# A change to a kernel

A Trainium2 kernel in Tile. Each change is traced through the code before it is run; then its result is given, and at the end why.

## The reference

~~~python
import numpy as np
import jax
import jax.numpy as jnp
def _softmax(x, axis=-1):
    return jax.nn.softmax(x, axis=axis)
def _gelu(x):
    return jax.nn.gelu(x, approximate=True)
def _silu(x):
    return jax.nn.silu(x)
def _sigmoid(x):
    return jax.nn.sigmoid(x)
def _layernorm(x, axis=-1, eps=1e-05):
    m = jnp.mean(x, axis=axis, keepdims=True)
    v = jnp.var(x, axis=axis, keepdims=True)
    return (x - m) / jnp.sqrt(v + eps)
def _scatter_add(tgt, idx, src, axis=0):
    return tgt.at[idx].add(src)
def _segment_sum(src, seg, n):
    return jax.ops.segment_sum(src, seg, n)
kernel_name = 'mk_xattn_seq_d1_seqx_r2_e184a8'
def setup_inputs(seed: int=0):
    np.random.seed(seed)
    _w = jnp.asarray
    def _rec_inputs():
        import jax
        import jax.numpy as jnp
        _rk = jax.random.key(seed)
        x = -0.0001108 + 0.9999 * jax.random.normal(jax.random.fold_in(_rk, 1), (2, 2048, 640), jnp.float32)
        _lenS = 2048 - jax.random.randint(jax.random.fold_in(_rk, 7), (2,), 0, max(1, 2048 // 4) + 1, jnp.int32)
        _lenS2 = 154 - jax.random.randint(jax.random.fold_in(_rk, 8), (2,), 0, max(1, 154 // 4) + 1, jnp.int32)
        _ctx_2048P = jax.random.normal(jax.random.fold_in(_rk, 11), (2, 16, 1024), jnp.float32)
        _ctx_2048c = jax.random.dirichlet(jax.random.fold_in(_rk, 511), 0.3 * jnp.ones((16,), jnp.float32), (2, 154))
        _ctx_2048t = jnp.einsum('bsk,bkd->bsd', _ctx_2048c, _ctx_2048P)
        _ctx_2048t = _ctx_2048t * jax.lax.rsqrt(jnp.mean(jnp.square(_ctx_2048t)) + 1e-12) * 0.953939
        ctx_2048 = -0.000395056 + 1.00006 * (_ctx_2048t + 0.3 * jax.random.normal(jax.random.fold_in(_rk, 611), (2, 154, 1024), jnp.float32))
        return (x, ctx_2048)
    x, ctx_2048 = _rec_inputs()
    def _L0_xattn_setup():
        import jax, jax.numpy as jnp
        import numpy as np
        NUM_HEADS = 20
        TEXT_LEN = 77
        IP_SCALE = 1.0
        def _attend(q, k, v, sm_scale):
            scores = jnp.einsum('bhsd,bhld->bhsl', q, k) * sm_scale
            probs = jax.nn.softmax(scores, axis=-1)
            return jnp.einsum('bhsl,bhld->bhsd', probs, v)
        def _split_heads(x, h):
            b, s, c = x.shape
            return x.reshape(b, s, h, c // h).transpose(0, 2, 1, 3)
        def _merge_heads(x):
            b, h, s, d = x.shape
            return x.transpose(0, 2, 1, 3).reshape(b, s, h * d)
        key = jax.random.key(seed)
        ks = jax.random.split(key, 8)
        B, S, C, CC, L = (8, 2048, 640, 1024, TEXT_LEN + 4)
        sd_q = 1.0 / np.sqrt(C)
        sd_kv = 1.0 / np.sqrt(CC)
        return {'hidden_states': jax.random.normal(ks[0], (B, S, C), jnp.float32), 'encoder_hidden_states': jax.random.normal(ks[1], (B, L, CC), jnp.float32), 'Wq': jax.random.normal(ks[2], (C, C), jnp.float32) * sd_q, 'Wk': jax.random.normal(ks[3], (C, CC), jnp.float32) * sd_kv, 'Wv': jax.random.normal(ks[4], (C, CC), jnp.float32) * sd_kv, 'Wk_ip': jax.random.normal(ks[5], (C, CC), jnp.float32) * sd_kv, 'Wv_ip': jax.random.normal(ks[6], (C, CC), jnp.float32) * sd_kv, 'Wo': jax.random.normal(ks[7], (C, C), jnp.float32) * sd_q, 'bo': jnp.zeros((C,), jnp.float32)}
    _L0_xattn_all = _L0_xattn_setup()
    _L0_xattn_in = {k: v for k, v in _L0_xattn_all.items() if k in ('Wq', 'Wk', 'Wv', 'Wk_ip', 'Wv_ip', 'Wo', 'bo')}
    del _L0_xattn_all
    return {'x': x, 'ctx_2048': ctx_2048, 'L0_xattn_Wq': _L0_xattn_in['Wq'], 'L0_xattn_Wk': _L0_xattn_in['Wk'], 'L0_xattn_Wv': _L0_xattn_in['Wv'], 'L0_xattn_Wk_ip': _L0_xattn_in['Wk_ip'], 'L0_xattn_Wv_ip': _L0_xattn_in['Wv_ip'], 'L0_xattn_Wo': _L0_xattn_in['Wo'], 'L0_xattn_bo': _L0_xattn_in['bo']}
def reference(x, ctx_2048, L0_xattn_Wq, L0_xattn_Wk, L0_xattn_Wv, L0_xattn_Wk_ip, L0_xattn_Wv_ip, L0_xattn_Wo, L0_xattn_bo):
    import jax
    import jax.numpy as jnp
    def _L0_xattn_ref(hidden_states, encoder_hidden_states, Wq, Wk, Wv, Wk_ip, Wv_ip, Wo, bo):
        import jax, jax.numpy as jnp
        import numpy as np
        NUM_HEADS = 20
        TEXT_LEN = 77
        IP_SCALE = 1.0
        def _attend(q, k, v, sm_scale):
            scores = jnp.einsum('bhsd,bhld->bhsl', q, k) * sm_scale
            probs = jax.nn.softmax(scores, axis=-1)
            return jnp.einsum('bhsl,bhld->bhsd', probs, v)
        def _split_heads(x, h):
            b, s, c = x.shape
            return x.reshape(b, s, h, c // h).transpose(0, 2, 1, 3)
        def _merge_heads(x):
            b, h, s, d = x.shape
            return x.transpose(0, 2, 1, 3).reshape(b, s, h * d)
        residual = hidden_states
        B, S, C = hidden_states.shape
        H = NUM_HEADS
        D = C // H
        sm_scale = 1.0 / jnp.sqrt(jnp.asarray(D, hidden_states.dtype))
        text = encoder_hidden_states[:, :TEXT_LEN, :]
        ip = encoder_hidden_states[:, TEXT_LEN:, :]
        q = _split_heads(hidden_states @ Wq.T, H)
        k = _split_heads(text @ Wk.T, H)
        v = _split_heads(text @ Wv.T, H)
        out_text = _merge_heads(_attend(q, k, v, sm_scale))
        k_ip = _split_heads(ip @ Wk_ip.T, H)
        v_ip = _split_heads(ip @ Wv_ip.T, H)
        out_ip = _merge_heads(_attend(q, k_ip, v_ip, sm_scale))
        out = out_text + IP_SCALE * out_ip
        out = out @ Wo.T + bo
        return out + residual
    x = _L0_xattn_ref(x, ctx_2048, L0_xattn_Wq, L0_xattn_Wk, L0_xattn_Wv, L0_xattn_Wk_ip, L0_xattn_Wv_ip, L0_xattn_Wo, L0_xattn_bo)
    return x
_drawn_inputs = setup_inputs
def setup_inputs(seed=0):
    import zlib
    import numpy as np
    out = dict(_drawn_inputs(seed))
    spreads = {'L0_xattn_bo': (0.0, 0.1)}
    factors = {}
    for name, (base, spread) in spreads.items():
        noise = np.random.default_rng([zlib.crc32(name.encode()), seed]).standard_normal(out[name].shape)
        drawn = base * np.exp(spread * noise) if base else spread * noise
        out[name] = jnp.asarray(drawn.astype(out[name].dtype))
    for name, factor in factors.items():
        out[name] = (out[name] * factor).astype(out[name].dtype)
    return out
~~~

## The kernel

This version passes the check below.

~~~python
from contextlib import ExitStack
import concourse.bass as bass
import concourse.tile as tile
from concourse import mybir
from concourse.bass import ds, ts
from concourse._compat import with_exitstack
F32 = mybir.dt.float32
AF = mybir.ActivationFunctionType
ALU = mybir.AluOpType
AX = mybir.AxisListType
B, S, C, CC, LT = 2, 2048, 640, 1024, 154
H, D, TEXT = 20, 32, 77
IP = LT - TEXT
@with_exitstack
def kernel_body(
    ctx: ExitStack,
    tc: tile.TileContext,
    xT: bass.AP,
    ctxT: bass.AP,
    WqT: bass.AP,
    WkT: bass.AP,
    WkipT: bass.AP,
    WvT: bass.AP,
    WvipT: bass.AP,
    WoT: bass.AP,
    bo: bass.AP,
    outT: bass.AP,
):
    nc = tc.nc
    P = 128
    NC = C // P
    NCC = CC // P
    G = P // D
    TB = 512
    NH = 2
    BLK = NH * TB
    NT = BLK // P
    NBLK = B * S // BLK
    GROUPS = ((0, 3), (3, 3), (6, 2))
    L = TEXT
    assert TEXT == IP
    NK = (2 * L + D - 1) // D
    LP = NK * D
    SCALE = 1.0 / float(D) ** 0.5
    NM = NBLK * NC
    NV = NBLK * NH * NC
    OPEN = 4
    LEAD = (2, 1)
    FETCH = 3
    const = ctx.enter_context(tc.tile_pool(name="const", bufs=1))
    qpool = ctx.enter_context(tc.tile_pool(name="qpool", bufs=5))
    small = ctx.enter_context(tc.tile_pool(name="small", bufs=4))
    opool = ctx.enter_context(tc.tile_pool(name="opool", bufs=2))
    rpool = ctx.enter_context(tc.tile_pool(name="rpool", bufs=4))
    psum = ctx.enter_context(tc.tile_pool(name="psum", bufs=1, space=bass.MemoryType.PSUM))
    banks = [psum.tile([P, TB], F32, name=f"bank_{n}") for n in range(2 * G)]
    LOW, HIGH = banks[:G], banks[G:]
    turn = []
    def turn_to(half, n=G):
        turn[:] = half[:1] if n == 1 else (half[: min(n, G) - 1] + half[-1:]) * 2
    def bank():
        return turn.pop(0)
    wq = const.tile([P, NC, C], F32, name="wq")
    bo_sb = const.tile([P, NC], F32, name="bo_sb")
    kT = const.tile([P, NC, B, 2, L], F32, name="kT")
    v4 = const.tile([P, NC, G, NK, D], F32, name="v4")
    xs = [const.tile([P, NC, BLK], F32, name=f"x_{n}") for n in range(2)]
    aTs = [const.tile([P, NC, BLK], F32, name=f"aT_{n}") for n in range(2)]
    tT = const.tile([P, NT, G, NK, D], F32, name="tT")
    wide = [const.tile([P, 3, G, LP], F32, name=f"pb3_{n}") for n in range(3)]
    narrow = const.tile([P, 2, G, LP], F32, name="pb2")
    for t in wide + [narrow]:
        nc.gpsimd.memset(t[:, :, :, 2 * L :], 0.0)
    vTs = [const.tile([P, B, LP], F32, name=f"vT_{n}") for n in range(2)]
    vS = const.tile([P, NC, B, LP], F32, name="vS")
    for t in vTs:
        nc.gpsimd.memset(t[:, :, 2 * L :], 0.0)
    wo_ct = const.tile([P, NC * C], F32, name="wo_ct")
    wo = wo_ct.rearrange("p (k o) -> p k o", k=NC)
    cT = wo_ct[:, : NCC * B * LT].rearrange("p (k b t l) -> p k b t l", k=NCC, b=B, t=2)
    wslots = [aTs[1][:, n, :].rearrange("p (k o) -> p k o", k=NCC) for n in range(NC)]
    ctx.enter_context(tc.manual_schedule())
    def block_of(m):
        j, c = divmod(m, NC)
        return j, c, j * BLK // S
    wlist = [
        (src, c) for c in range(NC) for src in (WkT, WkipT, WvT, WvipT)
    ]
    loaded = []
    def load_w():
        n = len(loaded)
        if n < len(wlist):
            src, c = wlist[n]
            w = wslots[n % len(wslots)]
            nc.sync.dma_start(
                out=w, in_=src[:, ts(c, P)].rearrange("(k p) o -> p k o", p=P)
            )
            loaded.append(w)
    def project_kv(n, t):
        out = bank()[:, : B * L].rearrange("p (b l) -> p b l", b=B)
        for k in range(NCC):
            nc.tensor.matmul(
                out, loaded[n][:, k, :], cT[:, k, :, t, :], start=(k == 0), stop=(k == NCC - 1)
            )
        load_w()
        return out
    def project_k(c, t):
        nc.scalar.copy(kT[:, c, :, t, :], project_kv(4 * c + t, t))
    def project_v(c, t):
        nc.scalar.copy(vTs[c % 2][:, :, ds(t * L, L)], project_kv(4 * c + 2 + t, t))
    def square_v(c):
        nc.vector.transpose(
            vS[:, c].rearrange("p b l -> p (b l)"),
            vTs[c % 2].rearrange("p b l -> p (b l)"),
        )
    def spread_v(c, b):
        for g in range(G):
            for r in range(G):
                nc.sync.dma_start(
                    out=v4[r * D : (r + 1) * D, c, g].rearrange("p k d -> p (k d)"),
                    in_=vS[g * D : (g + 1) * D, c, b],
                )
    slices = []
    def load_x():
        if slices:
            j, h, k = slices.pop(0)
            nc.sync.dma_start(
                out=xs[j % 2][:, k, ts(h, TB)], in_=xT[ts(k, P), ds(j * BLK + h * TB, TB)]
            )
    qTs = {}
    def queries(m, h):
        if m >= NM:
            return
        j, c, _ = block_of(m)
        pq = bank()
        for k in range(NC):
            nc.tensor.matmul(
                pq,
                wq[:, k, ts(c, P)],
                xs[j % 2][:, k, ts(h, TB)],
                start=(k == 0),
                stop=(k == NC - 1),
            )
        qT = qpool.tile([P, TB], F32, tag="qT", name=f"qT_{m}_{h}")
        nc.scalar.copy(qT, pq)
        qTs[(m, h)] = qT
    def pb_of(m, s):
        return narrow if s == 2 else wide[(2 * m + s) % 3]
    def keys_of(m, s):
        return pb_of(m, s)[:, :, :, : 2 * L]
    def rows_of(m, s):
        return keys_of(m, s).rearrange("p n g (t l) -> p (n g) t l", l=L)
    def scores(m, s, ps):
        _, c, b = block_of(m)
        first, n = GROUPS[s]
        for t in range(n):
            h, st = divmod(first + t, TB // P)
            for g in range(G):
                nc.tensor.matmul(
                    ps[g][:, ts(t, 2 * L)],
                    qTs[(m, h)][g * D : (g + 1) * D, ts(st, P)],
                    kT[g * D : (g + 1) * D, c, b].rearrange("p t l -> p (t l)"),
                    start=True,
                    stop=True,
                )
    def take(m, s, ps):
        n = GROUPS[s][1]
        for g in range(G):
            nc.scalar.copy(
                keys_of(m, s)[:, :, g], ps[g][:, : n * 2 * L].rearrange("p (n l) -> p n l", n=n)
            )
    def maxima(m, s):
        n = GROUPS[s][1] * G
        mx = small.tile([P, n, 2], F32, tag=f"mx{n}", name=f"mx_{m}_{s}")
        nc.vector.tensor_reduce(mx, rows_of(m, s), AX.X, ALU.max)
        nc.gpsimd.tensor_tensor(
            rows_of(m, s), rows_of(m, s), mx.unsqueeze(3).to_broadcast([P, n, 2, L]), ALU.subtract
        )
    def exponential(m, s):
        e = keys_of(m, s).rearrange("p n g l -> p (n g) l")
        nc.scalar.activation(e, e, AF.Exp, scale=SCALE)
    rdens = {}
    def sums(m, s):
        n = GROUPS[s][1] * G
        den = small.tile([P, n, 2], F32, tag=f"den{n}", name=f"den_{m}_{s}")
        nc.vector.tensor_reduce(den, rows_of(m, s), AX.X, ALU.add)
        rden = small.tile([P, n, 2], F32, tag=f"rden{n}", name=f"rden_{m}_{s}")
        nc.vector.reciprocal(rden, den)
        rdens[s] = rden
    def normalise(m, s):
        n = GROUPS[s][1] * G
        nc.gpsimd.tensor_tensor(
            rows_of(m, s), rows_of(m, s), rdens[s].unsqueeze(3).to_broadcast([P, n, 2, L]), ALU.mult
        )
    def soften(m, s):
        exponential(m, s)
        sums(m, s)
        normalise(m, s)
    def transpose(m, s):
        first, n = GROUPS[s]
        nc.vector.transpose(
            tT[:, first : first + n].rearrange("p n g k s -> p (n g k s)"),
            pb_of(m, s).rearrange("p n g l -> p (n g l)"),
        )
    def attend(m, pa):
        c = block_of(m)[1]
        for k in range(NK):
            for r in range(G):
                rows = slice(r * D, (r + 1) * D)
                for g in range(G):
                    nc.tensor.matmul(
                        pa[r][g * D : (g + 1) * D, : NT * D],
                        v4[rows, c, g, k, :],
                        tT[rows, :, g, k, :],
                        start=(k == 0),
                        stop=(k == NK - 1),
                    )
    def take_attention(m, pa):
        j, c, _ = block_of(m)
        rows = aTs[j % 2][:, c, :].rearrange("p (n r s) -> p r n s", n=NT, r=G)
        for r in range(G):
            nc.scalar.copy(rows[:, r], pa[r][:, : NT * D].rearrange("p (n s) -> p n s", n=NT))
    class Out:
        def __init__(self, v):
            self.v = v
            self.j, r = divmod(v, NH * NC)
            self.h, self.o = divmod(r, NC)
            self.tok = ds(self.j * BLK + self.h * TB, TB)
            self.res = self.po = None
            self.k = 0
        def fetch(self):
            if self.res is None:
                self.res = rpool.tile([P, TB], F32, tag="res", name=f"res_{self.v}")
                nc.sync.dma_start(out=self.res, in_=xT[ts(self.o, P), self.tok])
        def step(self):
            if self.po is None:
                self.po = bank()
            nc.tensor.matmul(
                self.po,
                wo[:, self.k, ts(self.o, P)],
                aTs[self.j % 2][:, self.k, ts(self.h, TB)],
                start=(self.k == 0),
                stop=(self.k == NC - 1),
            )
            self.k += 1
        def store(self):
            ot = opool.tile([P, TB], F32, tag="ot", name=f"ot_{self.v}")
            nc.vector.scalar_tensor_tensor(
                ot, self.po, bo_sb[:, self.o : self.o + 1], self.res, ALU.add, ALU.add
            )
            nc.sync.dma_start(out=outT[ts(self.o, P), self.tok], in_=ot)
    outs = [Out(v) for v in range(NV)]
    opened, finished = [], []
    attended = [0] * NBLK
    def fill(n, most=OPEN):
        while n > 0:
            o = next((o for o in opened if o.k < attended[o.j]), None)
            if o is None:
                v = len(finished) + len(opened)
                if v == NV or len(opened) == most or attended[outs[v].j] == 0:
                    return
                outs[v].fetch()
                opened.append(outs[v])
                continue
            o.step()
            n -= 1
            if o.k == NC:
                opened.remove(o)
                finished.append(o)
    stored = []
    def flush():
        for o in finished[len(stored) :]:
            o.store()
            stored.append(o)
            for o in outs[len(stored) : len(stored) + FETCH]:
                o.fetch()
    def load_wq(lo, hi):
        nc.sync.dma_start(
            out=wq[:, :, lo * P : hi * P],
            in_=WqT[:, lo * P : hi * P].rearrange("(k p) o -> p k o", p=P),
        )
    for k in range(NC):
        nc.scalar.dma_start(out=wq[:, k, :P], in_=WqT[ts(k, P), :P])
    for h in range(NH):
        for k in range(NC):
            nc.sync.dma_start(out=xs[0][:, k, ts(h, TB)], in_=xT[ts(k, P), ts(h, TB)])
    load_wq(1, 2)
    half = NCC // 2
    for k in (0, half):
        nc.sync.dma_start(
            out=wo_ct[:, ds(k * B * LT, half * B * LT)].rearrange("p (k n) -> p k n", k=half),
            in_=ctxT[ds(k * P, half * P), :].rearrange("(k p) n -> p k n", p=P),
        )
        load_w()
    load_wq(2, 3)
    load_w()
    load_w()
    load_w()
    load_wq(3, NC)
    nc.sync.dma_start(out=bo_sb, in_=bo.rearrange("(c p) -> p c", p=P))
    turn_to(HIGH)
    for m, h in ((0, 0), (0, 1), (1, 0)):
        queries(m, h)
    turn_to(HIGH, NH)
    for t in range(2):
        project_k(0, t)
    def plan(m):
        q = [lambda h=h: queries(m + LEAD[h], h) for h in range(NH)]
        out = lambda: fill(NC)
        if m < NC:
            v = [lambda t=t: project_v(m, t) for t in range(2)]
            k = [lambda t=t: project_k(m + 1, t) for t in range(2) if m + 1 < NC]
            return q[:1] + v, k + q[1:]
        if m == NM - 1:
            return [out], [out] + [lambda: fill(NC - 1)] * OPEN
        if m == NM - 2:
            return [out], [out, q[1]]
        if m % NC == 0:
            return q, [out] * 2
        return [out, q[0]], [out, q[1]]
    def is_late(m):
        return m in (NC, NM - 1) or (m > NC and m % NC == 1)
    for m in range(NM + 1):
        j, c, _ = block_of(m)
        new = m < NM
        old = m >= 1
        after1, after2 = plan(m) if new else ([], [])
        flush()
        if new:
            for g, half in ((0, LOW), (1, HIGH)):
                scores(m, g, half)
            for g, half in ((0, LOW), (1, HIGH)):
                take(m, g, half)
        turn_to(LOW, len(after1))
        ahead = len(after1)
        if ahead > 1 and 2 < m < NM - 2 and c > 0:
            ahead -= 1
        short = new and (len(after1) == 1 or m == 0)
        late = is_late(m)
        if old and not late:
            transpose(m - 1, 2)
        if new:
            maxima(m, 0)
        if late:
            transpose(m - 1, 1)
        if new and not short:
            maxima(m, 1)
        if late:
            transpose(m - 1, 2)
        if c == 1 and j + 1 < NBLK:
            slices.extend((j + 1, h, k) for h in range(NH) for k in range(NC))
        for work in after1[:ahead]:
            work()
            load_x()
        flush()
        if new:
            if short:
                maxima(m, 1)
            else:
                soften(m, 0)
        for work in after1[ahead:]:
            work()
            load_x()
        flush()
        if m < NC:
            square_v(m)
            spread_v(m, 0)
        if new:
            scores(m, 2, HIGH)
        if old:
            attend(m - 1, LOW)
        if new:
            take(m, 2, HIGH)
            maxima(m, 2)
            if short:
                soften(m, 0)
                if old:
                    take_attention(m - 1, LOW)
            soften(m, 1)
        if old:
            if not short:
                take_attention(m - 1, LOW)
            attended[(m - 1) // NC] += 1
            if (m - 1) // NC == NBLK // B - 1:
                spread_v((m - 1) % NC, 1)
        turn_to(HIGH, len(after2))
        if new:
            transpose(m, 0)
        for work in after2[:-1]:
            work()
            load_x()
        flush()
        if new:
            soften(m, 2)
        for work in after2[-1:]:
            work()
            load_x()
        if m >= NC and (c == 0 or m == NM - 2):
            flush()
        if new and not is_late(m + 1):
            transpose(m, 1)
        if m == NC - 1:
            nc.sync.dma_start(out=wo, in_=WoT.rearrange("(c p) o -> p c o", p=P))
    turn_to(LOW)
    while len(finished) < NV:
        fill(NC)
        flush()
_TOKENS = ("x", "ctx_2048")
_MATS = ("L0_xattn_Wq", "L0_xattn_Wk", "L0_xattn_Wk_ip", "L0_xattn_Wv", "L0_xattn_Wv_ip", "L0_xattn_Wo")
_INS = _TOKENS + _MATS + ("L0_xattn_bo",)
def kernel(**inputs):
    import numpy as _np
    import concourse.bacc as _bacc
    import concourse.tile as _tile
    from concourse import mybir as _mybir
    from concourse.bass_utils import run_bass_kernel_spmd as _run
    nc = _bacc.Bacc("TRN2", target_bir_lowering=False, num_devices=1)
    arrays, args = {}, []
    for name in _INS:
        a = _np.asarray(inputs[name])
        if name in _TOKENS:
            a = a.reshape(-1, a.shape[-1])
        if a.ndim == 2:
            a = a.T
        a = _np.ascontiguousarray(a)
        arrays[f"in_{name}_dram"] = a
        args.append(nc.dram_tensor(f"in_{name}_dram", a.shape, _mybir.dt.from_np(a.dtype), kind="ExternalInput").ap())
    args.append(nc.dram_tensor("out_0_dram", (C, B * S), _mybir.dt.float32, kind="ExternalOutput").ap())
    with _tile.TileContext(nc) as tc:
        kernel_body(tc, *args)
    r = _run(nc, [arrays], core_ids=[0])
    got = r.results[0]["out_0_dram"]
    return _np.ascontiguousarray(got.T).reshape(B, S, C)
~~~

## The check

Each version is built for the chip and then run in the instruction-level simulator with its race detector on. The run must end, and the outputs must be finite and agree with the reference within bounds. A version can fail by a data race, a semaphore race, a deadlock, NaN or inf, wrong values, a read of memory that it has not written, or a refusal by the build. The simulator fills memory that was never written with NaN and refuses most reads of bytes that still belong to an earlier tile. Tile gives a tile its slot at its first write; tiles of one tag take their slots in the order in which the code first writes them, while other ready work may be reordered; a deadlock over slots is found when the kernel is built.

## Change 1, to the kernel above

~~~diff
--- before.py
+++ after.py
@@ -102,10 +102,10 @@
             nc.tensor.matmul(
                 out, loaded[n][:, k, :], cT[:, k, :, t, :], start=(k == 0), stop=(k == NCC - 1)
             )
-        load_w()
         return out
     def project_k(c, t):
         nc.scalar.copy(kT[:, c, :, t, :], project_kv(4 * c + t, t))
+        load_w()
     def project_v(c, t):
         nc.scalar.copy(vTs[c % 2][:, :, ds(t * L, L)], project_kv(4 * c + 2 + t, t))
     def square_v(c):
@@ -120,11 +120,13 @@
                     out=v4[r * D : (r + 1) * D, c, g].rearrange("p k d -> p (k d)"),
                     in_=vS[g * D : (g + 1) * D, c, b],
                 )
+            if b == 0 and g < 2:
+                load_w()
     slices = []
     def load_x():
         if slices:
             j, h, k = slices.pop(0)
-            nc.sync.dma_start(
+            nc.scalar.dma_start(
                 out=xs[j % 2][:, k, ts(h, TB)], in_=xT[ts(k, P), ds(j * BLK + h * TB, TB)]
             )
     qTs = {}
@@ -298,6 +300,10 @@
     load_w()
     load_wq(3, NC)
     nc.sync.dma_start(out=bo_sb, in_=bo.rearrange("(c p) -> p c", p=P))
+    warm = tT[:, 0].rearrange("p g k s -> p (g k s)")[:, :P]
+    nc.vector.memset(warm, 0.0)
+    for _ in range(7):
+        nc.tensor.matmul(LOW[0][:, :P], warm, warm, start=True, stop=True)
     turn_to(HIGH)
     for m, h in ((0, 0), (0, 1), (1, 0)):
         queries(m, h)
@@ -319,7 +325,7 @@
             return q, [out] * 2
         return [out, q[0]], [out, q[1]]
     def is_late(m):
-        return m in (NC, NM - 1) or (m > NC and m % NC == 1)
+        return m == NC or (m > NC and m % NC == 1)
     for m in range(NM + 1):
         j, c, _ = block_of(m)
         new = m < NM
@@ -333,7 +339,7 @@
                 take(m, g, half)
         turn_to(LOW, len(after1))
         ahead = len(after1)
-        if ahead > 1 and 2 < m < NM - 2 and c > 0:
+        if ahead > 1 and 2 < m < NM - 2:
             ahead -= 1
         short = new and (len(after1) == 1 or m == 0)
         late = is_late(m)
@@ -347,11 +353,10 @@
             maxima(m, 1)
         if late:
             transpose(m - 1, 2)
-        if c == 1 and j + 1 < NBLK:
+        if m == 1 or (m >= NC and c == 0 and j + 1 < NBLK):
             slices.extend((j + 1, h, k) for h in range(NH) for k in range(NC))
         for work in after1[:ahead]:
             work()
-            load_x()
         flush()
         if new:
             if short:
@@ -360,7 +365,6 @@
                 soften(m, 0)
         for work in after1[ahead:]:
             work()
-            load_x()
         flush()
         if m < NC:
             square_v(m)
@@ -377,10 +381,16 @@
                 if old:
                     take_attention(m - 1, LOW)
             soften(m, 1)
+            if short:
+                soften(m, 2)
         if old:
             if not short:
                 take_attention(m - 1, LOW)
             attended[(m - 1) // NC] += 1
+            if m == NC - 1:
+                nc.scalar.dma_start(out=wo, in_=WoT.rearrange("(c p) o -> p c o", p=P))
+                for o in outs[:FETCH]:
+                    o.fetch()
             if (m - 1) // NC == NBLK // B - 1:
                 spread_v((m - 1) % NC, 1)
         turn_to(HIGH, len(after2))
@@ -388,19 +398,17 @@
             transpose(m, 0)
         for work in after2[:-1]:
             work()
+        flush()
+        if new and not short:
+            soften(m, 2)
+        for _ in range(4):
             load_x()
-        flush()
-        if new:
-            soften(m, 2)
         for work in after2[-1:]:
             work()
-            load_x()
         if m >= NC and (c == 0 or m == NM - 2):
             flush()
         if new and not is_late(m + 1):
             transpose(m, 1)
-        if m == NC - 1:
-            nc.sync.dma_start(out=wo, in_=WoT.rearrange("(c p) o -> p c o", p=P))
     turn_to(LOW)
     while len(finished) < NV:
         fill(NC)
~~~

### Trace

1. The diff, hunk by hunk.
- `project_kv` loses `load_w()`. `project_k` gains one after its copy (slots `aTs[1][:, n, :]`, sync queue).
- `spread_v` gains `load_w()` for `b == 0 and g < 2`.
- `load_x` moves from the sync to the scalar queue (`xs`).
- A `warm` view of `tT[:, 0]` is zeroed and multiplied seven times into `LOW[0]`.
- `is_late` drops `NM - 1`.
- `ahead` drops `c > 0`, which affects m = 5, 10, 15.
- The `slices` refill moves to m = 1 and to c == 0.
- Both `load_x()` calls around `after1` go, and four calls follow the flush in `after2`.
- `soften(m, 2)` moves earlier for short m.
- The `wo` load moves up inside m = 4, on scalar, and `outs[:3]` are fetched there (`rpool`, tag `res`).

2. Weight slots: is any slot refilled before its last use, or used before its load? There are 5 slots and 20 entries. Five `load_w` calls precede the loop (n = 0..4).
- `project_k(0,0)` uses n=0, then loads 5 into slot 0. `project_k(0,1)` uses 1, then loads 6 into slot 1.
- m=0: `project_v(0,·)` uses 2 and 3. `spread_v(0,0)` loads 7 and 8 into slots 2 and 3. `project_k(1,0)` uses 4 and loads 9. `project_k(1,1)` uses 5 and loads 10.
- In general `spread_v(c,0)` loads 4c+7 and 4c+8, whose earlier users 4c+2 and 4c+3 are `project_v(c,·)` in `after1`, which precedes it.
- m=3: `spread_v(3,0)` loads 19, and the next call is stopped by `if n < len(wlist)`. `project_v(4,1)` at m=4 uses 19.

Every load precedes its use and follows its slot's former user in code order, so Tile's tracking gives the waits. `aTs[1]` is first written as attention output at m=6, from `(m-1)//NC == 1`, after all weights are used.

3. `load_x` and `xs`: are all slices issued before the queries that read them? Ten slices per block come out h=0 first, four per m.
- j=0: refill at m=1; 4 issued at m=1, 8 by m=2, 10 at m=3. `queries(5, 0)` runs in `after1` of m=3 and reads only h=0, the first five slices, all issued by m=2. `queries(5, 1)` runs at m=4, after all ten.
- j=1: refill at m=5; 4, 8 and 10 by m=7. `queries(10,0)` runs at m=8.
- j=2: refill at m=10, done at m=12. `queries(15,0)` runs at m=13.
- j=3: `j + 1 < NBLK` is 4 < 4, so nothing. At m=20, j is 4, nothing again.

Does a load overwrite a live block? At m=5 the target is `xs[0]`, block 0, whose last reader is `queries(4,1)`, issued at m=3. At m=10 the target is `xs[1]`, whose last reader `queries(9,1)` ran at m=8. Closed. Plain copies from ACT are HWDGE, which the Trainium skill's DMA page allows. The writes are waited on only by later work, and each load waits only on earlier work, so an in-order ACT stream cannot form a cycle here.

4. The warm-up. NK = 185//32 = 5, so `tT[:, 0]` holds 4·5·32 = 640 contiguous floats per partition; `[:, :P]` takes 128. The memset is fp32 into SBUF on Vector. The matmul has 128x128 stationary, 128 moving columns, fp32 output of 512 bytes in one bank. Is anything unwritten read? The memset covers all 128 partitions and columns used.

Does `LOW[0]` keep stale state? Each warm matmul has `start=True`; `scores(0, 0, LOW)` also writes with `start=True`, which the Trainium skill's PSUM page describes as clearing the bits and overwriting. Could warm and the row-tiled scores collide in the bank? Between them on PE lie 15 query matmuls and 16 projection matmuls into HIGH, and `scores` writes `LOW[0]` only with g = 0, whose operands start at partition 0 like those of the warm matmuls: the same row tile. ACT does not read `LOW[0]` until `take(0,0)`. The next write of that `tT` area is `transpose(0, 0)`, a Vector write after PE reads, tracked by Tile. Closed.

5. `is_late(19)` is now false (19 % 5 = 4). Is any transpose lost or doubled? The end of m=18 runs `transpose(18, 1)`, because `not is_late(19)`; it follows `soften(18, 1)`. Its target `tT[:, 3:6]` was last read by `attend(17)`, earlier in m=18. At m=19, `if old and not late` runs `transpose(18, 2)`, and the two late branches are skipped. Slices 0, 1 and 2 are each written once before `attend(18)`. At m=20 nothing changes, 20 % 5 being 0.

Wide slots are (2m+s)%3. At m=19, `take` writes slots 2 and 0; (18,1) sits in slot 1 and is already transposed. Closed.

6. `soften(m, 2)` for short m, that is m = 0, 18, 19 (one item in `after1`, or m == 0). It now comes after `take(m,2)`, `maxima(m, 2)` and `soften(m, 1)`. It is skipped later by `if new and not short`, so it runs exactly once. `narrow` is next read by `transpose(m, 2)` at m+1. `rdens[2]` is written by `sums` immediately before `normalise`. The tags with n=8 get one tile each per m, and the order across m is unchanged.

7. `ahead` at m = 5, 10, 15. `after1` is the two query calls, one now after `soften(m, 0)`. `turn` is LOW0, LOW3, LOW0, LOW3. Both banks were emptied by `take(m, 0, LOW)`, and their copies precede `attend(m-1, LOW)`. Do five qT slots suffice? At m=5 the live tiles are (5,1), (6,0), then (7,0), (6,1), plus (5,0), whose readers `scores(5,0)` and `scores(5,1)` are already issued. The maximum is 5, and the order of first writes is unchanged.

8. `wo` over `cT`. `cT` occupies the first 8·2·154 = 2464 of 3200 floats of `wo_ct`. Is any `cT` read left after the moved load? At m=4, `project_v(4,·)` is in `after1`, earlier. `project_k(5,·)` is excluded by `if m + 1 < NC`. None is left. The first reader of `wo` is `fill` at m=5. The scalar DMA waits on earlier work only.

9. Residual fetches. At m=4, tiles res 0, 1, 2 are written into 3 of 4 slots. At m=5, the first `fill(5)` opens v=0 (already fetched) and finishes it since `attended[0]` is 5. The flush stores 0 and fetches up to 3, so 4 tiles in 4 slots. Then v=1 finishes and the flush for c == 0 stores it and fetches 4, whose slot was released by store 0. `self.res is None` prevents a second fetch. Is a later fetch made before its slot's store? `fill` and `flush` keep their relative order for m ≥ 5: the only moved item at m=5, 10, 15 is a query, and the flush in `after2` still stands between the two works. So the sequence of fetches and stores beyond the first three is unaltered. Closed.

10. New space is nil: `warm` is a view, and no tile or pool was added. No transposing or casting DMA was added to ACT.

11. Weighing. No step leads to a failure. The riskiest new access is the reuse of `xs` and of the weight slots under the new load timing. It closes on `slices.extend` at c == 0, after the previous block's last query, and on four `load_x()` per m, finishing before `queries(m + 2, 0)` crosses the block. The forecast is a pass; remaining doubt lies in how queue timing on ACT meets the detector.

Verdict before the run: it passes the check (chance of passing: 89 in 100).

### Result

The version passed the check. It also gave the right result on a Trainium2 chip.

## Why change 1 passed

A near version gave wrong values:

~~~text
output 0 (2, 2048, 640): relative error 1.612e-01 (under 2e-2 is asked for); farthest at (1, 531, 619): 0.4526054859161377 for -1.840248703956604
~~~

From that version to this one:

~~~diff
--- before.py
+++ after.py
@@ -127,5 +127,5 @@
         if slices:
             j, h, k = slices.pop(0)
-            nc.sync.dma_start(
+            nc.scalar.dma_start(
                 out=xs[j % 2][:, k, ts(h, TB)], in_=xT[ts(k, P), ds(j * BLK + h * TB, TB)]
             )
@@ -326,5 +326,5 @@
         return [out, q[0]], [out, q[1]]
     def is_late(m):
-        return m in (NC, NM - 1) or (m > NC and m % NC == 1)
+        return m == NC or (m > NC and m % NC == 1)
     for m in range(NM + 1):
         j, c, _ = block_of(m)
@@ -354,5 +354,5 @@
         if late:
             transpose(m - 1, 2)
-        if m == 1 or (m > NC and c == 0 and j + 1 < NBLK):
+        if m == 1 or (m >= NC and c == 0 and j + 1 < NBLK):
             slices.extend((j + 1, h, k) for h in range(NH) for k in range(NC))
         for work in after1[:ahead]:
@@ -382,11 +382,16 @@
                     take_attention(m - 1, LOW)
             soften(m, 1)
+            if short:
+                soften(m, 2)
         if old:
             if not short:
                 take_attention(m - 1, LOW)
             attended[(m - 1) // NC] += 1
+            if m == NC - 1:
+                nc.scalar.dma_start(out=wo, in_=WoT.rearrange("(c p) o -> p c o", p=P))
+                for o in outs[:FETCH]:
+                    o.fetch()
             if (m - 1) // NC == NBLK // B - 1:
                 spread_v((m - 1) % NC, 1)
-        load_x()
         turn_to(HIGH, len(after2))
         if new:
@@ -394,19 +399,15 @@
         for work in after2[:-1]:
             work()
+        flush()
+        if new and not short:
+            soften(m, 2)
+        for _ in range(4):
             load_x()
-        flush()
-        if new:
-            soften(m, 2)
         for work in after2[-1:]:
             work()
-            load_x()
         if m >= NC and (c == 0 or m == NM - 2):
             flush()
         if new and not is_late(m + 1):
             transpose(m, 1)
-        if m == NC - 1:
-            for o in outs[:FETCH]:
-                o.fetch()
-            nc.sync.dma_start(out=wo, in_=WoT.rearrange("(c p) o -> p c o", p=P))
     turn_to(LOW)
     while len(finished) < NV:
~~~

The place most easily broken is the refill of `xs`: block 2's slices enter the list only at m = 5, through `m >= NC and c == 0 and j + 1 < NBLK`.

At m = 5, j = 1, so ten slices of block 2 are queued for `xs[0]`. Block 0's last reader, `queries(4, 1)`, was issued at m = 3. Four loads a step issue all ten by m = 7, and `queries(10, 0)` is issued at m = 8.

The near version tests `m > NC`, which is false at m = 5. Block 1 is still queued at m = 1 and block 3 at m = 10, but block 2 never is. Its queries then read block 0's x, left in `xs[0]`: written, finite, race-free and wrong. Block 2 is batch 1, tokens 0 to 1023, and the message's farthest element (1, 531, 619) lies there. `fetch` reads the residual from `xT` directly, so the damage comes through attention alone; that this accounts for the size 1.612e-01 is likely, not run in isolation.

The deciding rule comes from the code: a tile reused for another block needs its own load before the first read.

The trace in hindsight. Step 3 decided it: it ran the refill at m = 1, 5 and 10 and found `xs[0]` reloaded for block 2.

Step 11 is false in "finishing before `queries(m + 2, 0)` crosses the block": for block 1, eight slices are issued by m = 2 and the last two in `after2` of m = 3, after `queries(5, 0)` in `after1` of m = 3. That call needs only the five h = 0 slices, as step 3 had it.

The result settles the doubt about ACT queue timing and the detector for this version; the chip run also gave right values. No second fault was named.

To carry over. When the trigger for prefetching blocks into alternating buffers is rewritten, list the steps at which it fires and match each block to one; a boundary step dropped by `>` in place of `>=` leaves an older block's finite data in the buffer.
